# A change to a kernel

A Trainium2 kernel in Tile. Each change is traced through the code before it is run; then its result is given, and at the end why.

## The inputs

From the reference program:

~~~python
kernel_name = 'mk_adj_resnorm_d2_adj_512_871908'
def setup_inputs(seed: int = 0):
    np.random.seed(seed)
    _w = jnp.asarray
    def _rec_inputs():
        import jax
        import jax.numpy as jnp
        _gk = jax.random.key(seed)
        x = -0.001547 + 1.001 * jax.random.normal(jax.random.fold_in(_gk, 1), (128, 128, 512), jnp.float32)
        _a = jax.random.bernoulli(jax.random.fold_in(_gk, 2), 0.0625, (128, 128))
        _a = jnp.logical_or(_a, jnp.swapaxes(_a, -1, -2))
        _a = jnp.logical_or(_a, jnp.eye(128, dtype=bool))
        _af = _a.astype(jnp.float32)
        _af = _af * jax.random.uniform(jax.random.fold_in(_gk, 3), (128, 128), jnp.float32, 0.05, 0.237401)
        adj = _af
        return x, adj
    x, adj = _rec_inputs()
    def _L0_gnn_setup():
        import jax, jax.numpy as jnp
        import numpy as np
        key = jax.random.key(seed)
        k1, k2, k3, k4 = jax.random.split(key, 4)
        B, D, N = (4, 128, 512)
        scale = 1.0 / np.sqrt(2 * D)
        x = jax.random.normal(k1, (B, D, N), dtype=jnp.float32)
        W1 = jax.random.normal(k2, (D, D), dtype=jnp.float32) * scale
        W2 = jax.random.normal(k3, (D, D), dtype=jnp.float32) * scale
        b = jax.random.normal(k4, (D,), dtype=jnp.float32) * scale
        return {'x': x, 'W1': W1, 'W2': W2, 'b': b}
    _L0_gnn_all = _L0_gnn_setup()
    _L0_gnn_in = {k: v for k, v in _L0_gnn_all.items() if k in ('b', )}
    del _L0_gnn_all
    def _L1_gnn_setup():
        import jax, jax.numpy as jnp
        import numpy as np
        B, N, D, H = (16, 1025, 512, 8)
        LN_EPS = 1e-05
        def _make_mask(key, n):
            n_proto = n - 1
            adj = jax.random.bernoulli(key, 0.03, (n_proto, n_proto)).astype(jnp.float32)
            adj = jnp.clip(adj + adj.T + jnp.eye(n_proto, dtype=jnp.float32), 0.0, 1.0)
            mask = jnp.zeros((n, n), dtype=jnp.float32)
            mask = mask.at[0, :].set(1.0).at[:, 0].set(1.0)
            mask = mask.at[1:, 1:].set(adj)
            return mask
        key = jax.random.key(seed)
        ks = jax.random.split(key, 7)
        s = 1.0 / np.sqrt(D)
        return {'x': jax.random.normal(ks[0], (B, N, D), dtype=jnp.float32), 'w_qkv': jax.random.uniform(ks[1], (D, 3 * D), dtype=jnp.float32, minval=-s, maxval=s), 'w_proj': jax.random.uniform(ks[2], (D, D), dtype=jnp.float32, minval=-s, maxval=s), 'b_proj': jnp.zeros((D,), dtype=jnp.float32), 'ln_gamma': jnp.ones((D,), dtype=jnp.float32), 'ln_beta': jnp.zeros((D,), dtype=jnp.float32), 'attn_mask': _make_mask(ks[3], N)}
    _L1_gnn_all = _L1_gnn_setup()
    _L1_gnn_in = {k: v for k, v in _L1_gnn_all.items() if k in ('w_qkv', 'w_proj', 'b_proj', 'ln_gamma', 'ln_beta', )}
    del _L1_gnn_all
    return {
        "x": x,
        "adj": adj,
        "L0_gnn_b": _L0_gnn_in["b"],
        "L1_gnn_w_qkv": _L1_gnn_in["w_qkv"],
        "L1_gnn_w_proj": _L1_gnn_in["w_proj"],
        "L1_gnn_b_proj": _L1_gnn_in["b_proj"],
        "L1_gnn_ln_gamma": _L1_gnn_in["ln_gamma"],
        "L1_gnn_ln_beta": _L1_gnn_in["ln_beta"],
    }
~~~

## The kernel

This version passes the check below.

~~~python
from contextlib import ExitStack
import concourse.bass as bass
import concourse.tile as tile
from concourse import mybir
from concourse.masks import make_identity
from concourse._compat import with_exitstack
FP = mybir.dt.float32
AF = mybir.ActivationFunctionType
ALU = mybir.AluOpType
AX = mybir.AxisListType
H = 8
EPS = 1e-5
MASKED = -1e30
ORDER = ("p1", "p7", "p5", "p6", "p2", "p4", "p3")
B11, T1, B21, B22, T2, T3, T4 = range(7)
RIGHT = {"p1": B11, "p2": B21, "p3": B22, "p4": T4, "p5": T1, "p6": T2, "p7": T3}
BANK = {"p1": "a", "p2": "a", "p7": "c", "p4": "c", "p5": "d", "p3": "d", "p6": "b"}
@with_exitstack
def tile_adj_resnorm_d2(
    ctx: ExitStack,
    tc: tile.TileContext,
    x: bass.AP,
    adj: bass.AP,
    b0: bass.AP,
    w_qkv: bass.AP,
    w_proj: bass.AP,
    b_proj: bass.AP,
    ln_gamma: bass.AP,
    ln_beta: bass.AP,
    out: bass.AP,
):
    nc = tc.nc
    B, T, D = x.shape
    P = 128
    G = 4
    assert T == P and D == 512 and B % G == 0
    NG = B // G
    KC = D // P
    HD = D // H
    HP = H // 2
    scale = HD ** -0.5
    HT = 2 * P
    const = ctx.enter_context(tc.tile_pool(name="const", bufs=1))
    xpool = ctx.enter_context(tc.tile_pool(name="xpool", bufs=17))
    half = ctx.enter_context(tc.tile_pool(name="half", bufs=3))
    work = ctx.enter_context(tc.tile_pool(name="work", bufs=1))
    small = ctx.enter_context(tc.tile_pool(name="small", bufs=6))
    ps_b = ctx.enter_context(tc.tile_pool(name="ps_b", bufs=1, space=bass.MemoryType.PSUM))
    ps_2 = ctx.enter_context(tc.tile_pool(name="ps_2", bufs=1, space=bass.MemoryType.PSUM))
    ps_1 = ctx.enter_context(tc.tile_pool(name="ps_1", bufs=2, space=bass.MemoryType.PSUM))
    xt = {}
    def load_x(b):
        xt[b] = xpool.tile([P, D], FP, tag="xt", name=f"xt_{b}")
        nc.sync.dma_start(xt[b], x[b])
    adj_sb = const.tile([P, P], FP, name="adj_sb")
    b0_sb = const.tile([P, 1], FP, name="b0_sb")
    ident = const.tile([P, P], FP, name="ident")
    make_identity(nc, ident)
    mhalf = const.tile([P, 1], FP, name="mhalf")
    nc.vector.memset(mhalf, -0.5)
    W = {}
    def load_w(name, src):
        w = const.tile([P, 7, 2, HT], FP, name=f"w_{name}")
        W[name] = w
        s = src.rearrange("(h c p) (d f) -> h p d c f", p=P, c=2, d=2)
        for h in range(2):
            for d in range(2):
                nc.sync.dma_start(w[:, 2 * h + d], s[h, :, d])
    def weight_sums(name, engines, first=0):
        w = W[name]
        todo = [(T3, B22, T1), (T1, T1, B11), (T2, B22, T1), (T4, B21, T2)]
        for e, (o, i0, i1) in zip(engines, todo[first:]):
            e.tensor_tensor(w[:, o], w[:, i0], w[:, i1], op=ALU.subtract)
    def load_row(vec, name):
        t = const.tile([P, D], FP, name=name)
        nc.sync.dma_start(t, bass.AP(tensor=vec.tensor, offset=vec.offset, ap=[[0, P], [1, D]]))
        return t
    wsrc = {n: w_qkv[:, i * D : (i + 1) * D] for i, n in enumerate(("q", "k", "v"))}
    wsrc["o"] = w_proj
    nc.sync.dma_start(adj_sb, adj)
    load_x(0)
    load_x(1)
    nc.sync.dma_start(b0_sb, b0.rearrange("(p o) -> p o", o=1))
    load_x(2)
    load_x(3)
    load_w("q", wsrc["q"])
    load_w("k", wsrc["k"])
    load_x(4)
    beta_sb = load_row(ln_beta, "beta_sb")
    load_x(5)
    load_w("v", wsrc["v"])
    load_x(6)
    load_x(7)
    load_w("o", wsrc["o"])
    bproj_sb = load_row(b_proj, "bproj_sb")
    gamma_sb = load_row(ln_gamma, "gamma_sb")
    warm_ps = ps_1.tile([P, P], FP, tag="ps1", name="warm_ps")
    for _ in range(16):
        nc.tensor.transpose(warm_ps, ident, ident)
    adjT_ps = ps_1.tile([P, P], FP, tag="ps1", name="adjT_ps")
    nc.tensor.transpose(adjT_ps, adj_sb, ident)
    adjT = const.tile([P, P], FP, name="adjT")
    nc.scalar.copy(adjT, adjT_ps)
    mask = const.tile([P, P], FP, name="mask")
    mask_b = mask[:, None, :].to_broadcast([P, H, P])
    def stats(src, name):
        st = small.tile([P, 6], FP, tag="bnst", name=f"st_{name}")
        nc.vector.bn_stats(st, src)
        mv = small.tile([P, 2], FP, tag="mv", name=f"mv_{name}", bufs=8)
        nc.vector.bn_aggr(mv, st)
        return mv
    def rstd_of(mv, name):
        r = small.tile([P, 1], FP, tag="rstd", name=f"rstd_{name}", bufs=8)
        nc.gpsimd.tensor_scalar(r, mv[:, 1:2], EPS, None, op0=ALU.add)
        nc.gpsimd.tensor_tensor(r, r, mhalf, op=ALU.pow)
        return r
    norm0 = {}
    pa0 = {}
    def layer0_conv(b, ps=None):
        pa0[b] = ps_1.tile([P, D], FP, tag="ps1", name=f"pa_{b}") if ps is None else ps
        nc.tensor.matmul(pa0[b], adjT, xt[b], start=True, stop=True)
    def layer0_stats(b):
        mv = stats(xt[b], f"0_{b}")
        norm0[b] = mv, rstd_of(mv, f"0_{b}")
    def layer0_shift(b, eng=None):
        eng = eng or nc.gpsimd
        mv, rstd = norm0[b]
        r = small.tile([P, 1], FP, tag="r", name=f"r_{b}")
        nc.vector.tensor_reduce(r, pa0.pop(b), AX.X, ALU.max)
        eng.tensor_scalar(r, r, b0_sb, 0.0, op0=ALU.add, op1=ALU.max)
        m = small.tile([P, 1], FP, tag="m", name=f"m_{b}")
        eng.tensor_tensor(m, mv[:, 0:1], r, op=ALU.add)
        sh = small.tile([P, 1], FP, tag="sh", name=f"sh_{b}")
        eng.tensor_scalar(sh, r, m, rstd, op0=ALU.subtract, op1=ALU.mult)
        norm0[b] = rstd, sh
    def layer0_norm(b):
        rstd, sh = norm0.pop(b)
        nc.scalar.activation(xt[b], xt[b], AF.Identity, bias=sh, scale=rstd)
    xT = {}
    def transpose_x(b):
        h, j = b // 2, b % 2
        if h not in xT:
            xT[h] = half.tile([P, KC, HT], FP, tag="xT", name=f"xT_{h}")
        pt = ps_1.tile([P, KC, P], FP, tag="ps1", name=f"ptx_{b}")
        for c in range(KC):
            nc.tensor.transpose(pt[:, c, :], xt[b][:, c * P : (c + 1) * P], ident)
        nc.scalar.copy(xT[h][:, :, j * P : (j + 1) * P], pt)
    def add_beta(b):
        nc.gpsimd.tensor_tensor(xt[b], xt[b], beta_sb, op=ALU.add)
    lefts = {}
    def left_blocks(key, h0, h1):
        lefts[key] = {"p1": h0[:, 0:2, :], "p2": h0[:, 2:4, :], "a21": h1[:, 0:2, :], "p4": h1[:, 2:4, :]}
    def left_sums(key):
        s = lefts[key]
        def make(p, tag, i0, i1, op, bufs=1):
            s[p] = work.tile([P, 2, HT], FP, tag=tag, name=f"{tag}_{key[0]}{key[1]}", bufs=bufs)
            nc.vector.tensor_tensor(s[p], s[i0], s[i1], op=op)
        make("p7", "s3", "p1", "a21", ALU.subtract)
        make("p5", "s1", "a21", "p4", ALU.add)
        make("p6", "s2", "p5", "p1", ALU.subtract)
        make("p3", "s4", "p2", "p6", ALU.subtract, bufs=2)
    class Block:
        def __init__(self, name, w, left, transposed, dst):
            self.name, self.w, self.left, self.transposed = name, W[w], left, transposed
            self.dst = dst
            self.bank, self.t = {}, {}
        def tmp(self, n):
            self.t[n] = work.tile([P, 2, HT], FP, tag=f"b{n}", name=f"b{n}_{self.name}")
            return self.t[n]
        def multiply(self, p):
            bank, first = BANK[p], BANK[p] not in self.bank
            if first:
                self.bank[bank] = ps_b.tile([P, 2, HT], FP, tag=f"bank_{bank}", name=f"ps{bank}_{self.name}")
            ps, a, w = self.bank[bank], self.left[p], self.w[:, RIGHT[p]]
            for c in range(2):
                cs = slice(c * P, (c + 1) * P)
                for kc in range(2):
                    lhsT, rhs = (w[:, kc, cs], a[:, kc, :]) if self.transposed else (a[:, kc, cs], w[:, kc, :])
                    nc.tensor.matmul(
                        ps[:, c, :], lhsT, rhs, start=(first and c == 0 and kc == 0),
                        stop=(c == 1 and kc == 1), skip_group_check=True,
                    )
        def step(self, p):
            self.multiply(p)
            bank, t = self.bank, self.t
            add = lambda o, i0, i1: nc.vector.tensor_tensor(o, i0, i1, op=ALU.add)
            if p == "p1":
                nc.scalar.copy(self.tmp("t1"), bank["a"])
            elif p == "p7":
                nc.scalar.copy(self.tmp("t7"), bank["c"])
            elif p == "p5":
                add(self.tmp("t57"), bank["d"], t["t7"])
            elif p == "p6":
                add(self.tmp("u2"), bank["b"], t["t1"])
                add(self.dst(1, 1), t["t57"], t["u2"])
            elif p == "p2":
                nc.scalar.copy(self.dst(0, 0), bank["a"])
            elif p == "p4":
                add(self.dst(1, 0), bank["c"], t["u2"])
            elif p == "p3":
                add(self.dst(0, 1), bank["d"], t["u2"])
    qT, kT, vv, oT, oo = {}, {}, {}, {}, {}
    def qk_block(name, store, g):
        for h in (2 * g, 2 * g + 1):
            store[h] = half.tile([P, KC, HT], FP, tag="qkv", name=f"{name}T_{h}", bufs=8)
        dst = lambda t, d: store[2 * g + t][:, 2 * d : 2 * d + 2, :]
        return Block(f"{name}{g}", name, lefts["x", g], True, dst)
    def row_block(name, w, store, left, g, tag, bufs):
        for h in (2 * g, 2 * g + 1):
            store[h] = half.tile([P, 2, D], FP, tag=tag, name=f"{name}_{h}", bufs=bufs)
        dst = lambda t, d: store[2 * g + t][:, :, d * HT : (d + 1) * HT]
        return Block(f"{name}{g}", w, left, False, dst)
    E = {}
    def scores(b):
        h, j = b // 2, b % 2
        ts = slice(j * P, (j + 1) * P)
        psc = ps_2.tile([P, 2, HP, P], FP, tag="ps2", name=f"psc_{b}")
        for hp in range(HP):
            for s in range(2):
                rs = slice(s * HD, (s + 1) * HD)
                nc.tensor.matmul(psc[:, s, hp, :], qT[h][rs, hp, ts], kT[h][rs, hp, ts], start=True, stop=True)
        e = work.tile([P, H, P], FP, tag="e", name=f"e_{b}", bufs=2)
        nc.vector.scalar_tensor_tensor(
            e, psc.rearrange("p s a m -> p (s a) m"), scale, mask_b, op0=ALU.mult, op1=ALU.add,
        )
        nmax = small.tile([P, H], FP, tag="nmax", name=f"nmax_{b}", bufs=2)
        nc.vector.tensor_reduce(nmax, e, AX.X, ALU.max, negate=True)
        E[b] = e, nmax
    def exps(b):
        e, nmax = E[b]
        sums = small.tile([P, H], FP, tag="sums", name=f"sums_{b}", bufs=2)
        for j in range(H):
            nc.scalar.activation(
                e[:, j, :], e[:, j, :], AF.Exp, bias=nmax[:, j : j + 1], accum_out=sums[:, j : j + 1],
            )
        E[b] = e, sums
    def normalize(b):
        e, sums = E[b]
        rsum = small.tile([P, H], FP, tag="rsum", name=f"rsum_{b}", bufs=2)
        nc.vector.reciprocal(rsum, sums)
        nc.vector.tensor_tensor(e, e, rsum[:, :, None].to_broadcast([P, H, P]), op=ALU.mult)
    eT = {}
    def transpose_e(b):
        e, _ = E.pop(b)
        ppt = ps_2.tile([P, H, P], FP, tag="ps2", name=f"ppt_{b}")
        for j in range(H):
            nc.tensor.transpose(ppt[:, j, :], e[:, j, :], ident)
        eT[b] = work.tile([P, H, P], FP, tag="eT", name=f"eT_{b}")
        nc.scalar.copy(eT[b], ppt)
    def attend(b):
        h, j = b // 2, b % 2
        if j == 0:
            oT[h] = half.tile([P, KC, HT], FP, tag="oT", name=f"oT_{h}")
        et = eT.pop(b)
        pav = ps_1.tile([P, HP, P], FP, tag="ps1", name=f"pav_{b}")
        for hp in range(HP):
            for s in range(2):
                hd = 2 * hp + s
                nc.tensor.matmul(
                    pav[s * HD : (s + 1) * HD, hp, :], vv[h][:, j, hd * HD : (hd + 1) * HD],
                    et[:, s * HP + hp, :], start=True, stop=True,
                )
        nc.scalar.copy(oT[h][:, :, j * P : (j + 1) * P], pav)
    F = {}
    def end1(b):
        o = oo[b // 2][:, b % 2, :]
        nc.vector.tensor_tensor(o, o, bproj_sb, op=ALU.add)
        mv = stats(o, f"1_{b}")
        F[b] = mv, rstd_of(mv, f"1_{b}")
    def end2(b):
        o = oo[b // 2][:, b % 2, :]
        mv, rstd = F[b]
        t = work.tile([P, D], FP, tag="t", name=f"t_{b}", bufs=2)
        nc.vector.scalar_tensor_tensor(t, o, mv[:, 0:1], gamma_sb, op0=ALU.subtract, op1=ALU.mult)
        nc.vector.scalar_tensor_tensor(t, t, rstd, o, op0=ALU.mult, op1=ALU.add)
        y = xt[b]
        nc.vector.tensor_tensor(y, t, y, op=ALU.add)
        mv2 = stats(y, f"2_{b}")
        rstd2 = rstd_of(mv2, f"2_{b}")
        sh = small.tile([P, 1], FP, tag="sh2", name=f"sh2_{b}")
        nc.gpsimd.tensor_scalar(sh, mv2[:, 0:1], rstd2, -1.0, op0=ALU.mult, op1=ALU.mult)
        F[b] = rstd2, sh
    def end3(b):
        rstd2, sh = F.pop(b)
        y = xt.pop(b)
        nc.scalar.activation(y, y, AF.Identity, bias=sh, scale=rstd2)
        nc.sync.dma_start(out[b], y)
    wo = W["o"]
    def plain_o(b):
        raise NotImplementedError
    events = []
    def at(i, k, f, *a):
        events.append(((i, k), len(events), f, a))
    def x_sums(g):
        left_blocks(("x", g), xT[2 * g], xT[2 * g + 1])
        left_sums(("x", g))
    def o_sums(g):
        left_blocks(("o", g), oT[2 * g], oT[2 * g + 1])
        left_sums(("o", g))
    def block_at(slot, make, order=ORDER):
        box = []
        at(slot, -0.5, lambda: box.append(make()))
        for k, p in enumerate(order):
            at(slot, k, lambda p=p: box[0].step(p))
    for b in range(B):
        g, j = b // G, b % G
        at(b, 1.1, scores, b)
        at(b, 2.1, exps, b)
        at(b, 5.1, normalize, b)
        at(b + 1, 3.1, transpose_e, b)
        at(b + 1, 5.2, attend, b)
        if g >= 1:
            early = b == G
            pre = G * (g - 2) + 2 + j
            if b >= 2 * G:
                at(pre - 2, 6.1, load_x, b)
            at(pre - 1 + early, 2.2, layer0_conv, b)
            at(pre - 1 + early, 2.3, layer0_stats, b)
            at(pre - 1 + early, 2.4, layer0_shift, b)
            at(pre, 0.1 + 3 * early, layer0_norm, b)
            at(pre, 4.1, transpose_x, b)
            at(pre, 5.3, add_beta, b)
        post = G * (g + 1) + 2 + j
        at(post, 0.2, end1, b)
        at(post, 3.2, end2, b)
        at(post, 6.2, end3, b)
    for g in range(NG):
        if g >= 1:
            at(G * (g - 1) + 1, 6.3, x_sums, g)
        order = ORDER if g else ("p1", "p2", "p7", "p5", "p6", "p4", "p3")
        block_at(G * (g - 1) + 2, lambda g=g: qk_block("q", qT, g), order)
        block_at(G * (g - 1) + 3, lambda g=g: qk_block("k", kT, g))
        block_at(G * g, lambda g=g: row_block("v", "v", vv, lefts["x", g], g, "qkv", 8))
        at(G * (g + 1), 6.3, o_sums, g)
        block_at(G * (g + 1) + 1, lambda g=g: row_block("o", "o", oo, lefts["o", g], g, "o", 3))
    V, GP = nc.vector, nc.gpsimd
    for b, bank in enumerate("abcd"):
        layer0_conv(b, ps_b.tile([P, D], FP, tag=f"bank_{bank}", name=f"pa_{b}"))
    layer0_stats(0)
    layer0_stats(1)
    weight_sums("q", [GP, GP])
    layer0_shift(0, V)
    layer0_norm(0)
    transpose_x(0)
    layer0_stats(2)
    layer0_shift(1, V)
    layer0_norm(1)
    transpose_x(1)
    layer0_stats(3)
    layer0_shift(2, V)
    layer0_norm(2)
    layer0_shift(3, V)
    layer0_norm(3)
    weight_sums("q", [V, V], 2)
    V.tensor_scalar(mask, adj_sb, 0.0, MASKED, op0=ALU.is_equal, op1=ALU.mult)
    xT[1] = half.tile([P, KC, HT], FP, tag="xT", name="xT_1")
    left_blocks(("x", 0), xT[0], xT[1])
    at(-2, -0.3, transpose_x, 2)
    at(-2, 0.1, transpose_x, 3)
    at(-2, 0.2, left_sums, ("x", 0))
    at(-2, 3.3, lambda: [add_beta(b) for b in range(G)])
    at(-2, 3.5, weight_sums, "k", [GP, GP, GP, GP])
    at(-1, 3.5, weight_sums, "v", [GP, GP, GP, GP])
    at(0, 4.5, weight_sums, "o", [GP, GP, GP, GP])
    for _, _, f, a in sorted(events, key=lambda e: e[:2]):
        f(*a)
    last = {}
    for i in list(nc.cur_bb.bb.instructions):
        if i.engine in last:
            tc.add_manual_dep(
                i, last[i.engine],
                mybir.DependencyInfo(mybir.DependencyClass.NoSync, mybir.DependencyReason.DATA),
                reason="order",
            )
        last[i.engine] = i.name
_INS = [
    "x", "adj", "L0_gnn_b", "L1_gnn_w_qkv", "L1_gnn_w_proj", "L1_gnn_b_proj",
    "L1_gnn_ln_gamma", "L1_gnn_ln_beta",
]
def kernel(**inputs):
    import numpy as _np
    import concourse.bacc as _bacc
    import concourse.tile as _tile
    from concourse.bass_utils import run_bass_kernel_spmd as _run
    nc = _bacc.Bacc("TRN2", target_bir_lowering=False, num_devices=1)
    arrays, args = {}, []
    for name in _INS:
        a = _np.ascontiguousarray(inputs[name])
        arrays[f"in_{name}_dram"] = a
        args.append(nc.dram_tensor(f"in_{name}_dram", a.shape, mybir.dt.from_np(a.dtype), kind="ExternalInput").ap())
    args.append(nc.dram_tensor("out_dram", inputs["x"].shape, FP, kind="ExternalOutput").ap())
    with _tile.TileContext(nc) as tc:
        tile_adj_resnorm_d2(tc, *args)
    r = _run(nc, [arrays], core_ids=[0])
    return r.results[0]["out_dram"]
~~~

## The check

Each version is built for the chip and then run in the instruction-level simulator with its race detector on. The run must end, and the outputs must be finite and agree with the reference within bounds. A version can fail by a data race, a semaphore race, a deadlock, NaN or inf, wrong values, a read of memory that it has not written, or a refusal by the build. The simulator fills memory that was never written with NaN and refuses most reads of bytes that still belong to an earlier tile. Tile gives a tile its slot at its first write; tiles of one tag take their slots in the order in which the code first writes them, while other ready work may be reordered; a deadlock over slots is found when the kernel is built. The race detector takes semaphore waits and drains, with what follows from them, as order. Queue order serves between TensorE's matmuls and transposes, except in the row-tile case below; on another engine it does not order a compute instruction's write after an earlier compute instruction's read, whatever the distance. It also counts as data races, when nothing orders them, two engines on one PSUM bank and 32-partition quadrant, reads included; two matmuls from different row tiles of one tiling mode into one bank and quadrant; and two Pool instructions in which different Q7 cores both read or both write the same 16 partitions, the cores being counted from each operand's start partition. A wait on an engine's compute instruction covers its earlier compute instructions. Most reads of SBUF or PSUM bytes last written under another tensor's name are refused, padding included.

## Change 1, to the kernel above

~~~diff
--- before.py
+++ after.py
@@ -12,7 +12,8 @@
 EPS = 1e-5
 MASKED = -1e30
 ORDER = ("p1", "p7", "p5", "p6", "p2", "p4", "p3")
-B11, T1, B21, B22, T2, T3, T4 = range(7)
+B11, T1, B21, B22, T2, T3, T4, KEPT = range(8)
+B12 = {"q": T1, "k": T1, "v": T1, "o": KEPT}
 RIGHT = {"p1": B11, "p2": B21, "p3": B22, "p4": T4, "p5": T1, "p6": T2, "p7": T3}
 BANK = {"p1": "a", "p2": "a", "p7": "c", "p4": "c", "p5": "d", "p3": "d", "p6": "b"}
 @with_exitstack
@@ -60,15 +61,15 @@
     nc.vector.memset(mhalf, -0.5)
     W = {}
     def load_w(name, src):
-        w = const.tile([P, 7, 2, HT], FP, name=f"w_{name}")
+        w = const.tile([P, 8 if name == "o" else 7, 2, HT], FP, name=f"w_{name}")
         W[name] = w
         s = src.rearrange("(h c p) (d f) -> h p d c f", p=P, c=2, d=2)
         for h in range(2):
             for d in range(2):
-                nc.sync.dma_start(w[:, 2 * h + d], s[h, :, d])
+                nc.sync.dma_start(w[:, B12[name] if (h, d) == (0, 1) else 2 * h + d], s[h, :, d])
     def weight_sums(name, engines, first=0):
-        w = W[name]
-        todo = [(T3, B22, T1), (T1, T1, B11), (T2, B22, T1), (T4, B21, T2)]
+        w, b12 = W[name], B12[name]
+        todo = [(T3, B22, b12), (T1, b12, B11), (T2, B22, T1), (T4, B21, T2)]
         for e, (o, i0, i1) in zip(engines, todo[first:]):
             e.tensor_tensor(w[:, o], w[:, i0], w[:, i1], op=ALU.subtract)
     def load_row(vec, name):
@@ -81,22 +82,17 @@
     load_x(0)
     load_x(1)
     nc.sync.dma_start(b0_sb, b0.rearrange("(p o) -> p o", o=1))
-    load_x(2)
-    load_x(3)
+    for b in range(2, G + 2):
+        load_x(b)
     load_w("q", wsrc["q"])
     load_w("k", wsrc["k"])
-    load_x(4)
     beta_sb = load_row(ln_beta, "beta_sb")
-    load_x(5)
     load_w("v", wsrc["v"])
-    load_x(6)
-    load_x(7)
+    load_x(G + 2)
+    load_x(G + 3)
     load_w("o", wsrc["o"])
     bproj_sb = load_row(b_proj, "bproj_sb")
     gamma_sb = load_row(ln_gamma, "gamma_sb")
-    warm_ps = ps_1.tile([P, P], FP, tag="ps1", name="warm_ps")
-    for _ in range(16):
-        nc.tensor.transpose(warm_ps, ident, ident)
     adjT_ps = ps_1.tile([P, P], FP, tag="ps1", name="adjT_ps")
     nc.tensor.transpose(adjT_ps, adj_sb, ident)
     adjT = const.tile([P, P], FP, name="adjT")
@@ -261,10 +257,10 @@
                     et[:, s * HP + hp, :], start=True, stop=True,
                 )
         nc.scalar.copy(oT[h][:, :, j * P : (j + 1) * P], pav)
-    F = {}
+    F, PO = {}, {}
     def end1(b):
         o = oo[b // 2][:, b % 2, :]
-        nc.vector.tensor_tensor(o, o, bproj_sb, op=ALU.add)
+        nc.vector.tensor_tensor(o, PO.pop(b, o), bproj_sb, op=ALU.add)
         mv = stats(o, f"1_{b}")
         F[b] = mv, rstd_of(mv, f"1_{b}")
     def end2(b):
@@ -285,9 +281,19 @@
         y = xt.pop(b)
         nc.scalar.activation(y, y, AF.Identity, bias=sh, scale=rstd2)
         nc.sync.dma_start(out[b], y)
-    wo = W["o"]
     def plain_o(b):
-        raise NotImplementedError
+        h, j = b // 2, b % 2
+        if h not in oo:
+            oo[h] = half.tile([P, 2, D], FP, tag="o", name=f"o_{h}")
+        po = ps_1.tile([P, D], FP, tag="ps1", name=f"po_{b}")
+        for d in range(2):
+            for kc in range(KC):
+                w = W["o"][:, ((B11, KEPT), (B21, B22))[kc // 2][d], kc % 2]
+                nc.tensor.matmul(
+                    po[:, d * HT : (d + 1) * HT], oT[h][:, kc, j * P : (j + 1) * P], w,
+                    start=(d == 0 and kc == 0), stop=(d == 1 and kc == KC - 1), skip_group_check=True,
+                )
+        PO[b] = po
     events = []
     def at(i, k, f, *a):
         events.append(((i, k), len(events), f, a))
@@ -297,11 +303,12 @@
     def o_sums(g):
         left_blocks(("o", g), oT[2 * g], oT[2 * g + 1])
         left_sums(("o", g))
-    def block_at(slot, make, order=ORDER):
+    def block_at(make, places):
         box = []
-        at(slot, -0.5, lambda: box.append(make()))
-        for k, p in enumerate(order):
-            at(slot, k, lambda p=p: box[0].step(p))
+        at(places[0][0], places[0][1] - 0.5, lambda: box.append(make()))
+        for i, k, p in places:
+            at(i, k, lambda p=p: box[0].step(p))
+    in_slot = lambda i, order=ORDER: [(i, k, p) for k, p in enumerate(order)]
     for b in range(B):
         g, j = b // G, b % G
         at(b, 1.1, scores, b)
@@ -310,54 +317,73 @@
         at(b + 1, 3.1, transpose_e, b)
         at(b + 1, 5.2, attend, b)
         if g >= 1:
-            early = b == G
             pre = G * (g - 2) + 2 + j
             if b >= 2 * G:
                 at(pre - 2, 6.1, load_x, b)
-            at(pre - 1 + early, 2.2, layer0_conv, b)
+            if b >= G + 2:
+                at(pre - 1, 2.2, layer0_conv, b)
+            early = b == G
             at(pre - 1 + early, 2.3, layer0_stats, b)
             at(pre - 1 + early, 2.4, layer0_shift, b)
             at(pre, 0.1 + 3 * early, layer0_norm, b)
             at(pre, 4.1, transpose_x, b)
             at(pre, 5.3, add_beta, b)
-        post = G * (g + 1) + 2 + j
-        at(post, 0.2, end1, b)
-        at(post, 3.2, end2, b)
-        at(post, 6.2, end3, b)
+        n = 7 * (G * (g + 1) + 2 + j)
+        if g == NG - 2:
+            n = 7 * (B - 2) + 5 + 4 * j
+        if g < NG - 1:
+            at(n // 7, n % 7 + 0.2, end1, b)
+            at((n + 3) // 7, (n + 3) % 7 + 0.2, end2, b)
+            at((n + 6) // 7, (n + 6) % 7 + 0.2, end3, b)
     for g in range(NG):
         if g >= 1:
             at(G * (g - 1) + 1, 6.3, x_sums, g)
         order = ORDER if g else ("p1", "p2", "p7", "p5", "p6", "p4", "p3")
-        block_at(G * (g - 1) + 2, lambda g=g: qk_block("q", qT, g), order)
-        block_at(G * (g - 1) + 3, lambda g=g: qk_block("k", kT, g))
-        block_at(G * g, lambda g=g: row_block("v", "v", vv, lefts["x", g], g, "qkv", 8))
-        at(G * (g + 1), 6.3, o_sums, g)
-        block_at(G * (g + 1) + 1, lambda g=g: row_block("o", "o", oo, lefts["o", g], g, "o", 3))
+        block_at(lambda g=g: qk_block("q", qT, g), in_slot(G * (g - 1) + 2, order))
+        block_at(lambda g=g: qk_block("k", kT, g), in_slot(G * (g - 1) + 3))
+        places = in_slot(G * g)
+        if g == 0:
+            places = [(i // 7, i % 7, p) for i, p in zip((0, 2, 4, 6, 7, 9, 11), ORDER)]
+        block_at(lambda g=g: row_block("v", "v", vv, lefts["x", g], g, "qkv", 8), places)
+        if g < NG - 1:
+            at(G * (g + 1), 6.3, o_sums, g)
+            i = G * (g + 1) + 1
+            places = in_slot(i)
+            if g == NG - 2:
+                places = [(i + n // 7, n % 7, p) for n, p in zip((0, 2, 4, 6, 7, 9, 11), ORDER)]
+            block_at(lambda g=g: row_block("o", "o", oo, lefts["o", g], g, "o", 3), places)
+    for j in range(G):
+        b = B - G + j
+        at(b + 1, 6.4, plain_o, b)
+        at(b + 1, 6.5, end1, b)
+        at(b + 2, 0.6, end2, b)
+        at(b + 2, 3.6, end3, b)
     V, GP = nc.vector, nc.gpsimd
     for b, bank in enumerate("abcd"):
         layer0_conv(b, ps_b.tile([P, D], FP, tag=f"bank_{bank}", name=f"pa_{b}"))
-    layer0_stats(0)
-    layer0_stats(1)
-    weight_sums("q", [GP, GP])
+    start_ps = ps_2.tile([P, 2, D], FP, tag="ps2", name="start_ps")
+    for j in range(2):
+        layer0_conv(G + j, start_ps[:, j])
+    for b in range(3):
+        layer0_stats(b)
     layer0_shift(0, V)
     layer0_norm(0)
-    transpose_x(0)
-    layer0_stats(2)
     layer0_shift(1, V)
     layer0_norm(1)
-    transpose_x(1)
+    transpose_x(0)
     layer0_stats(3)
     layer0_shift(2, V)
     layer0_norm(2)
+    transpose_x(1)
     layer0_shift(3, V)
     layer0_norm(3)
-    weight_sums("q", [V, V], 2)
+    weight_sums("q", [GP, GP, V, V])
     V.tensor_scalar(mask, adj_sb, 0.0, MASKED, op0=ALU.is_equal, op1=ALU.mult)
     xT[1] = half.tile([P, KC, HT], FP, tag="xT", name="xT_1")
     left_blocks(("x", 0), xT[0], xT[1])
-    at(-2, -0.3, transpose_x, 2)
-    at(-2, 0.1, transpose_x, 3)
-    at(-2, 0.2, left_sums, ("x", 0))
+    at(-2, 0.1, transpose_x, 2)
+    at(-2, 0.2, transpose_x, 3)
+    at(-2, 0.3, left_sums, ("x", 0))
     at(-2, 3.3, lambda: [add_beta(b) for b in range(G)])
     at(-2, 3.5, weight_sums, "k", [GP, GP, GP, GP])
     at(-1, 3.5, weight_sums, "v", [GP, GP, GP, GP])
~~~

### Trace

1. Hunks in order.
 - Constants: `KEPT` is index 7, and `B12` maps q, k and v to T1 and o to KEPT.
 - `load_w`/`weight_sums`: w_o gets 8 slots, and B12 is read through `b12`.
 - Loads: x4 and x5 move before the weights; `warm_ps` goes.
 - `end1` may read PSUM through `PO`. `plain_o` writes tag ps1 and then, through end1, tag o.
 - `block_at` takes places.
 - Event loop: conv events for b=4,5 go; v0 and o30 are spread over two slots; the ends of group 30 move; group 31 uses `plain_o`.
 - Start-up: `start_ps` in tag ps2 holds convs 4 and 5; stats, shifts, transposes and q sums are reordered.

2. SBUF bytes per partition, small tiles padded to 32.
 - const: weights 3×14336+16384=59392, rows 6144, four [P,P] tiles 2048, two columns 64: 67648.
 - xpool: 17×2048=34816.
 - half: xT 12288, qkv 32768, oT 12288, o 12288: 69632.
 - work: s1-s3 6144, s4 4096, four b-temporaries 8192, e 8192, eT 4096, t 4096: 34816.
 - small: bnst 192, mv 256, rstd 256, r/m/sh/sh2 768, nmax/sums/rsum 192: 1664.
 - Sum: 208576. The Trainium skill's SBUF page gives 224 KiB less 16 KiB of scratch, about 208 KiB. About 4,200 bytes remain.
 - PSUM: 4+2+2 banks, unchanged, since `start_ps` [P,2,512] is 4 KiB like psc.

3. Are the o weights right? (h,d)=(0,1) lands in slot 7; (0,0), (1,0), (1,1) land in 0, 2, 3. Sums: T3=B22-B12, T1=B12-B11 into slot 1 (never loaded for o, only written here), T2=B22-T1, T4=B21-T2. `RIGHT` reads T1 only after `weight_sums` at (0,4.5); o0 starts in slot 5. For q, k and v the formulas are the old ones. Slots 0, 2, 3 and 7 are never overwritten, so `plain_o` reads true blocks.

4. `plain_o` arithmetic: kc 0..3 gives h=kc//2, c=kc%2, matching "(h c p)", and d picks columns. lhsT is [128,128], rhs [128,256]. The matmul with d=0, kc=0 has start and clears the bits of the whole bank; d=1, kc=0 has no start, finds clear bits and overwrites, the first idiom of the PSUM page. One group is open in that bank. end1 has one PSUM input and an SBUF row on VectorE, which is legal.

5. `start_ps`: does its slot come free before psc_0? Shifts 4 and 5 pop pa0. For b=4, pre=-2 and early=1, so (-2,2.4); for b=5, pre=-1, so also (-2,2.4). psc_0 is written at (0,1.1), later. Each conv fills its own bank. The convs read raw x; norms 4 and 5 come at (-2,3.1) and (-1,0.1). Conv 6 is at (-1,2.2), norm 6 at (0,0.1). No x is convolved after being normalised.

6. Start-up order: q0 p1 at (-2,0) reads xT_0, filled by transposes 0 and 1 before the events. Transposes 2 and 3 at 0.1 and 0.2 precede left_sums at 0.3; p7 is at (-2,2). p2 at (-2,1) needs only xT_0. Banks a-d are read by shifts 0-3 before q0. The T2 and T4 sums on VectorE follow GpSimd's T3 and T1 through tile dependencies. `warm_ps` had no reader.

7. v0 spread: p1 (0,0), p7 (0,2), p5 (0,4), p6 (0,6), p2 (1,0), p4 (1,2), p3 (1,4). attend(0) at (1,5.2) needs vv_0 from p2 and p3: both earlier. Slot 1 has no other block, so banks and temporaries are free. x_sums(1) at (1,6.3) follows p3, so s1-s3 may be rewritten.

8. xT has three slots. xT_0, xT_1, xT_2 (from b=4, at (-2,4.1)) fill them. xT_3 is first written by transpose_x(6) at (0,4.1), yet v0's p2 reads xT_0 only at (1,0). Before the change p2 stood at (0,4), ahead of it. Does this close a cycle?
 - The ScalarE copy into xT_3 waits for PE's p2. The engine chain at the end of the function holds all later ScalarE work behind the copy.
 - PE from there to p2: the transposes of x6, p6, p2. The transposes need xt[6] normalised at (0,0.1) and a ps1 slot, with pa_6 and ptx_5 already read. p6 needs s2 and bank b, last read by VectorE in k0. p2 needs bank a after the t1 copy at (0,0), which precedes on ScalarE.
 - None needs ScalarE work after (0,4.1). normalize(0) on VectorE uses sums from (0,2.1). p2 runs, xT_0 frees, the copy follows. It is a stall without a cycle.

9. Ordinary groups: n=7·(4(g+1)+2+j) gives end1 at +0.2, end2 at +3.2, end3 at +6.2, the old places. xt_17 loads at (9,6.1), after end3(0) at (6,6.2).

10. Group 30: o30 runs p1 (125,0) to p3 (126,4); b=120 has end1 at n=887, (126,5.2), after p3. b=123: end1 (128,3.2), end2 (128,6.2), end3 (129,2.2). Slot 126 has no q block, since g=32 does not exist. Nothing rewrites s1-s4 after o_sums(30) at (124,6.3).

11. Tag o, three slots. First writes run o_61 (125,6), o_62 by end1(124) at (125,6.5), o_60 (126,0). The last reader of o_59 is end2(119) at (125,3.2), so three slots are free. o_63 is first written at (127,6.5); o_62 was last read by end2(125) at (127,0.6). No VectorE write stands ahead of its own release.

12. Tag oT: oT_63 at (127,5.2) needs oT_60, last read by p2 at (126,0). plain_o(b) at (b+1,6.4) follows attend at 5.2. ps1: po is read by end1 at 6.5. mv and rstd have eight buffers and short lives; sh2 has six. Nothing overflows.

13. Races: new operands all start at partition 0, so the Pool cores match. Tile orders the new PSUM readers and writers; the row-tiled psc follows `start_ps` only after VectorE's reads release it.

14. Weighing: the riskiest access is xT_3's first write ahead of v0's p2. It is closed by PE needing nothing later from ScalarE: `places` puts only p6 between, fed by VectorE. The SBUF sum is close but fits. The forecast is a pass, with a small remainder for a slot deadlock.

Verdict before the run: it passes the check (chance of passing: 86 in 100).

### Result

The version passed the check.

## Why change 1 passed

A near version read memory that it had not written, or went out of bounds:

~~~text
RuntimeError: Attempt to read data for sbuf tensor o_60_18357 (id: 3625) accessed memory that's potentially conflicting with
  - o_59_17872 (line 206, id: 3540)
~~~

From that version to this one:

~~~diff
--- before.py
+++ after.py
@@ -329,9 +329,11 @@
             at(pre, 4.1, transpose_x, b)
             at(pre, 5.3, add_beta, b)
+        n = 7 * (G * (g + 1) + 2 + j)
+        if g == NG - 2:
+            n = 7 * (B - 2) + 5 + 4 * j
         if g < NG - 1:
-            post = G * (g + 1) + 2 + j
-            at(post, 0.2, end1, b)
-            at(post, 3.2, end2, b)
-            at(post, 6.2, end3, b)
+            at(n // 7, n % 7 + 0.2, end1, b)
+            at((n + 3) // 7, (n + 3) % 7 + 0.2, end2, b)
+            at((n + 6) // 7, (n + 6) % 7 + 0.2, end3, b)
     for g in range(NG):
         if g >= 1:
~~~

The tightest place is g=30, the last group whose o block is built from the seven products; group 31 uses `plain_o`. Its o block is spread by `zip((0, 2, 4, 6, 7, 9, 11), ORDER)` from slot 125, so o_60 gets its left half from p2 at (126,0) and its right half from p3 at (126,4). `end1` reads all 512 columns of one row block.

The near version kept `post = G * (g + 1) + 2 + j`, which puts end1(120) at (126,0.2): p2 has written, p3 has not. Tile had given o_60 its slot at its first write, so columns 256 to 511 still belonged to the slot's earlier tile. The message names that pair: a read of o_60 in conflict with o_59. That end1(120) is the reader is likely; the message does not print the instruction.

`n = 7 * (B - 2) + 5 + 4 * j` gives 887 for j=0, so end1(120) goes to (126,5.2), after p3. The `end1` calls of batches 121 to 123 follow at (127,2.2), (127,6.2) and (128,3.2), and o_61 is complete by p4 at (126,2).

The deciding rule comes from the code and the message: events emit in sorted order, and a read of bytes emitted before the tile's own write of them finds another tile's bytes, or bytes that were never written.

On a chip. No chip run of this version is shown, and a pass in the simulator leaves that open.

The trace in hindsight. The forecast was right. Step 10 decided it: it places p3 at (126,4) and end1(120) at n=887, (126,5.2), which is the order the near version lacked. Step 14 ranked the xT_3 write as riskiest; the run settles that no slot deadlock arises there, and that the 208576-byte SBUF sum fits. No step rested on left-out lines; the claim in step 8 that the stall makes no cycle was argued from the printed events.

To carry over. When a block's products are spread over more slots, recompute for each consumer the time of the last product that writes its tile, and check that the first whole-tile read is emitted after it.
